# Two gated cross-attention layers with routed expert feed-forward blocks, batch by group

A Trainium2 kernel in raw Bass, and a series of changes to it. Each change is traced through the code, then its result is given.

The kernel handles the batch in 16 groups of four and runs each group through the stages `N`, `L0A`, `Q`, `L0B`, `F0`, `L1`, `R1` and `F1`. `FIRST` and `LAST` are unrolled around a `Fori` loop of 14 trips, and each section mixes stages of neighbouring groups. TensorE writes scores, transposes and projections into the PSUM bank rings `PA` and `PD` and the bank `PM`, while ScalarE, VectorE and GpSimd work on SBUF buffers such as the four-slot ring `er`. Semaphores that only count upwards provide the order between engines: `at(sem, k)` adds k to the number of increments that the table `RAISED` assigns to all earlier stages. A wait therefore means what it says only if the rows of `RAISED` add up to the increments that the engines make.

## The inputs

The reference program's inputs, by name, type and shape:

~~~text
x: float32 [64, 128, 128]
ctx_1024: float32 [64, 120, 128]
mask_BxS2_if1: int32 [64, 120]
g_xattn: float32 [2]
g_ffn: float32 [2]
L0_xattn_ln_gamma: float32 [128]
L0_xattn_ln_beta: float32 [128]
L0_xattn_W_in: float32 [128, 1024]
L0_xattn_W_out: float32 [1024, 128]
L0_xattn_b_out: float32 [128]
L0_ffn_Wg_s: float32 [256, 128]
L0_ffn_Wu_s: float32 [256, 128]
L0_ffn_Wd_s: float32 [128, 256]
L0_ffn_Wg: float32 [8, 256, 128]
L0_ffn_Wu: float32 [8, 256, 128]
L0_ffn_Wd: float32 [8, 128, 256]
L0_ffn_Wr: float32 [8, 128]
L0_ffn_rb: float32 [8]
L1_xattn_Wq: float32 [128, 1024]
L1_xattn_bq: float32 [1024]
L1_xattn_Wk: float32 [128, 1024]
L1_xattn_bk: float32 [1024]
L1_xattn_Wv: float32 [128, 1024]
L1_xattn_bv: float32 [1024]
L1_xattn_Wo: float32 [1024, 128]
L1_xattn_bo: float32 [128]
L1_ffn_gate_w: float32 [8, 128]
L1_ffn_correction_bias: float32 [8]
L1_ffn_Wg: float32 [8, 128, 64]
L1_ffn_Wu: float32 [8, 128, 64]
L1_ffn_Wd: float32 [8, 64, 128]
L1_ffn_Wg_s: float32 [128, 64]
L1_ffn_Wu_s: float32 [128, 64]
L1_ffn_Wd_s: float32 [64, 128]
~~~

## The kernel

This version passes the check below. Parts that the changes do not touch are left out, as marked.

~~~python
from contextlib import ExitStack
import concourse.bass as bass
from concourse import mybir
F32 = mybir.dt.float32
I32 = mybir.dt.int32
ALU = mybir.AluOpType
ACT = mybir.ActivationFunctionType
AX_X = mybir.AxisListType.X
B, S, D = 64, 128, 128
SC = 120
H, DH = 16, 64
HD = H * DH
MT = HD // 128
NB = 4
G = B // NB
T = NB * S
TC = NB * SC
E = 8
I0 = 256
U0 = E + 1
U1 = E // 2 + 1
LN_EPS = 1e-5
COS_EPS = 1e-8
HALF_LOG_COS_EPS = -9.210340371976182
NORM2_MIN = 1e-19
MASKED = -1e30
ROUTE_SCALE = 2.5
HB = 4
BLK = NB * H // HB
A_BANKS, D_BANKS = 4, 3
RING = 4
A_JOBS = {"L0A": 2 + MT + 2 * NB, "L1": 2 + 2 * MT + BLK + 2 * NB, "R1": 1, "F0": 1 + 2 * U0, "F1": U1}
D_JOBS = {"L0A": 2 * NB, "Q": 1, "L0B": BLK + 2 * NB, "L1": 2 * NB + BLK, "F0": 2 * U0 + U0, "F1": U1 + 2 * (U1 - 1) + 1}
M_JOBS = {"L0A": 1, "L0B": 1, "L1": 1, "R1": 1, "F0": 1}
LN1 = {"stat": NB, "aggr": NB, "rstd": 2}
RAISED = {
    "N": {"stat": 2 * NB, "aggr": 2 * NB, "rstd": 9, "xn0": 2 * NB, "x_in": 16, "c_in": 16},
    "L0A": {"vsq": NB, "kn2": NB, "qsq": MT, "nrm": 8, "logs": 2, "vs": NB},
    "Q": {"scr": 16},
    "L0B": LN1 | {"xn1": NB, "zadd": BLK, "tanh": BLK, "res": 1, "zq_in": 16 * BLK // RING, "ab_in": 32 * NB},
    "L1": LN1 | {"xn3": NB, "mask": 2, "rmax": 2 * BLK, "exp": BLK, "rsum": BLK, "pnorm": BLK, "res": 1},
    "F0": LN1 | {"xn2": NB, "route": 7, "gate": 1, "craw_in": 16, "mask_in": 16},
    "R1": {"gate1": 1, "route1": 20},
    "F1": {"out": 16, "added": 3 * 2 * (U1 - 1)},
}
for _s in RAISED:
    RAISED[_s] = RAISED[_s] | {"a_full": A_JOBS.get(_s, 0), "a_done": A_JOBS.get(_s, 0),
                               "d_full": D_JOBS.get(_s, 0), "d_done": D_JOBS.get(_s, 0),
                               "m_full": M_JOBS.get(_s, 0), "m_done": M_JOBS.get(_s, 0)}
FIRST = [("N", 0), ("L0A", 0), ("Q", 0), ("L0B", 0), ("N", 1), ("L0A", 1), ("F0", 0), ("Q", 1)]
LOOP = [("L0B", 1), ("N", 2), ("L1", 0), ("L0A", 2), ("R1", 0), ("F0", 1), ("Q", 2), ("F1", 0)]
LAST = [("L0B", 1), ("L1", 0), ("R1", 0), ("F0", 1), ("F1", 0), ("L1", 1), ("R1", 1), ("F1", 1)]
TRIPS = G - 2
def raised(stages, sem):
    return sum(RAISED[s].get(sem, 0) for s, _ in stages)
class At:
    def __init__(self, section, index, t):
        self.section, self.index, self.t = section, index, t
    def stage(self):
        return self.section[self.index][0]
    def before(self):
        return At(self.section, self.index - 1, self.t)
    def __call__(self, sem, k=0):
        if self.section is FIRST:
            return raised(FIRST[: self.index], sem) + k
        if self.section is LOOP:
            each = raised(LOOP, sem)
            n = raised(FIRST, sem) + raised(LOOP[: self.index], sem) + k
            return self.t * each + n if each else n
        return raised(FIRST, sem) + TRIPS * raised(LOOP, sem) + raised(LAST[: self.index], sem) + k
def run_stages(eng, programs):
    for n, (stage, d) in enumerate(FIRST):
        programs.get(stage, nothing)(d, At(FIRST, n, 0))
    with eng.Fori(0, TRIPS) as t:
        for n, (stage, d) in enumerate(LOOP):
            programs.get(stage, nothing)(t + d, At(LOOP, n, t))
    for n, (stage, d) in enumerate(LAST):
        programs.get(stage, nothing)(TRIPS + d, At(LAST, n, 0))
def nothing(g, at):
    pass
def s_job(n):
    return n + sum(1 for k in range(2 * NB) if 2 * k + 3 < n)
def av_job(k):
    return min(2 * k + 4, BLK) + k
T_LAG, AV_LAG = 4, 6
def t_job(n):
    return 2 + 2 * MT + n + sum(1 for k in range(2 * NB) if 2 * k + 1 + AV_LAG - 1 < n + T_LAG)
def ot_job(k):
    return 2 + 2 * MT + min(2 * k + AV_LAG - T_LAG + 1, BLK) + k
def u0_job(u, half):
    return half if u == 0 else 2 + 3 * (u - 1) + half
def y0_job(u):
    return 3 * u + 4 if u < U0 - 1 else 3 * u + 2
def u1_job(u):
    return (0, 1)[u] if u < 2 else 3 * u - 3
def y1_job(u, part=0):
    if u == 0:
        return 2
    return (3 * u + 1 if u < U1 - 1 else 3 * u) + part
def flamingo_kernel(nc, x, ctx_in, mask, g_xattn, g_ffn, ln_gamma, ln_beta, w_in, w_out, b_out,
                    w0g, w0u, w0d, w0r, r0b, wq, bq, wk, bk, wv, bv, wo, bo,
                    w1r, c1b, w1g, w1u, w1d, w1gs, w1us, w1ds, out, scratch):
    with ExitStack() as ctx:
        def sb(name, shape, dt=F32):
            return ctx.enter_context(nc.sbuf_tensor(name, shape, dt))
        def sem(name):
            return ctx.enter_context(nc.semaphore(name))
# ... lines 108 to 159 left out
        v_sb = sb("v_sb", [SC, NB, HD])
        qsq = sb("qsq", [128, 2, T])
        n2 = sb("n2", [128, 2, NB * H])
        lg2 = sb("lg2", [128, 2, NB * H])
        rn0 = sb("rn0", [128, 2, NB * H])
        nw = sb("nw", [128, 2, NB * H])
        nw2 = sb("nw2", [128, 2, NB * H])
        qrow = sb("qrow", [128, 2, NB * H])
        qrowT = sb("qrowT", [128, 128])
        zk = sb("zk", [SC, NB * H])
        rkh = sb("rkh", [SC, NB * H])
        er = sb("er", [128, RING, HB * S])
        pT_hid = sb("pT_hid", [128, RING * HB * S])
        pT = pT_hid[0:SC, :].rearrange("p (r h q) -> p r h q", r=RING, h=HB)
        hid = pT_hid[:].rearrange("p (u r t) -> p u r t", u=2, r=2)
        ab = sb("ab", [128, 2, NB, S])
        oT = sb("oT", [128, 2, NB, S])
        rmx = sb("rmx", [128, RING, HB])
        nmx = sb("nmx", [128, RING, HB])
        rsm = sb("rsm", [128, RING, HB])
        rrc = sb("rrc", [128, RING, HB])
        vsq = sb("vsq", [SC, HD])
        sg = oT[:].rearrange("p a b q -> p a (b q)")
        lgt = sb("lgt", [128, NB, E])
        gth = sb("gth", [128, NB, E])
        lgt1 = sb("lgt1", [128, NB, E])
        gth1 = sb("gth1", [128, NB, E])
        prob = sb("prob", [128, NB, E])
        prob1 = sb("prob1", [128, NB, E])
        biased = sb("biased", [128, NB, E])
        gsum = sb("gsum", [128, NB, E // 2])
        gsel = sb("gsel", [128, NB, E // 2])
        choice = sb("choice", [128, NB, E])
        cmp_a = sb("cmp_a", [128, NB, E, E])
        cmp_b = sb("cmp_b", [128, NB, E, E])
        rank = sb("rank", [128, NB, E])
        wsel = sb("wsel", [128, NB, E])
# ... lines 197 to 200 left out
        PA = ctx.enter_context(nc.psum_tensor("PA", [128, A_BANKS, 512], F32))
        PD = ctx.enter_context(nc.psum_tensor("PD", [128, D_BANKS, 512], F32))
        PM = ctx.enter_context(nc.psum_tensor("PM", [128, 512], F32))
# ... lines 204 to 209 left out
        gated = sem("gated")
        scaled = sem("scaled")
        bvb = sem("bvb")
        bias1_full = sem("bias1_full")
        a_full, a_done = sem("a_full"), sem("a_done")
        d_full, d_done = sem("d_full"), sem("d_done")
        m_full, m_done = sem("m_full"), sem("m_done")
        x_loaded, c_loaded = sem("x_loaded"), sem("c_loaded")
        craw_loaded, mask_loaded = sem("craw_loaded"), sem("mask_loaded")
        stat, aggr, rstd = sem("stat"), sem("aggr"), sem("rstd")
        xn0_ready, xn1_ready, xn2_ready, xn3_ready = sem("xn0_ready"), sem("xn1_ready"), sem("xn2_ready"), sem("xn3_ready")
        vsq_ready, kn2_ready, qsq_ready = sem("vsq_ready"), sem("kn2_ready"), sem("qsq_ready")
        nrm, logs, scr_written = sem("nrm"), sem("logs"), sem("scr_written")
        zq_loaded = [sem(f"zq_loaded{i}") for i in range(RING)]
        ab_loaded = [sem(f"ab_loaded{i}") for i in range(2)]
        zadd, vs_ready, tanh_ready = sem("zadd"), sem("vs_ready"), sem("tanh_ready")
        res = sem("res")
        mask_ready = sem("mask_ready")
        rmax, exp_ready, rsum, pnorm = sem("rmax"), sem("exp_ready"), sem("rsum"), sem("pnorm")
        route, gate_ready, route1, gate1_ready = sem("route"), sem("gate_ready"), sem("route1"), sem("gate1_ready")
        added = sem("added")
        out_written = sem("out_written")
        x_g = x.rearrange("(g b) s d -> g s b d", b=NB)
        c_g = ctx_in.rearrange("(g b) s d -> g s b d", b=NB)
        out_g = out.rearrange("(g b) s d -> g s b d", b=NB)
        mask_g = mask.rearrange("(g b) s -> g (b s)", b=NB)
        SMALL = [(gamma_sb[:], ln_gamma.rearrange("(p a) -> p a", a=1)), (beta_sb[:], ln_beta.rearrange("(p a) -> p a", a=1)),
                 (gates_in[:, 0:2], g_xattn.rearrange("(a n) -> a n", a=1).broadcast_to([128, 2])),
                 (gates_in[:, 2:4], g_ffn.rearrange("(a n) -> a n", a=1).broadcast_to([128, 2])),
                 (bias0_sb[:], b_out.rearrange("(a n) -> a n", a=1).broadcast_to([128, D])),
                 (bias1_sb[:], bo.rearrange("(a n) -> a n", a=1).broadcast_to([128, D])),
                 (r0b_sb[:], r0b.rearrange("(a n) -> a n", a=1).broadcast_to([128, E])),
                 (c1b_sb[:], c1b.rearrange("(a n) -> a n", a=1).broadcast_to([128, E])),
                 (bq_sb[:], bq), (bk_sb[:], bk), (bv_sb[:], bv), (w0r_sb[:], w0r), (w1r_sb[:], w1r)]
        N_SMALL = 16 * len(SMALL)
        N_FFN1 = 16 * 9
        block = ctx.enter_context(nc.Block())
        @block.sync
        def _(sp):
            for dst, src in SMALL:
                sp.dma_start(dst, src).then_inc(w_small, 16)
            def s_n(g, at):
                if at.index:
                    sp.wait_ge(res, at("res"))
                sp.dma_start(x_in[:], x_g[g]).then_inc(x_loaded, 16)
                sp.dma_start(c_in[:], c_g[g]).then_inc(c_loaded, 16)
            def load_logs(g, n):
                sp.dma_start(er[0:SC, n % RING, :].rearrange("p (h q) -> p h q", h=HB),
                             scratch[g, n * HB:(n + 1) * HB, :].unsqueeze(0)
                             .broadcast_to([SC, HB, S])).then_inc(zq_loaded[n % RING], 16)
            def s_l0a(g, at):
                if at.section is FIRST and at.index == 1:
# ... lines 262 to 276 left out
            def s_q(g, at):
                sp.wait_ge(d_done, at("d_done", 1))
                sp.dma_start(scratch[g], qrowT[:]).then_inc(scr_written, 16)
                sp.wait_ge(scr_written, at("scr", 16))
                for n in range(RING):
                    load_logs(g, n)
            def s_l0b(g, at):
                for k in range(2 * NB):
                    if k >= 2:
                        sp.wait_ge(d_done, at("d_done", av_job(k - 2) + 1))
                    rows = scratch[g, NB * H + k * 8:NB * H + k * 8 + 8, :].rearrange("(m r) q -> r m q", r=2)
                    for p in range(2):
                        sp.dma_start(ab[64 * p:64 * p + 64, k % 2, :, :],
                                     rows[p].unsqueeze(0).broadcast_to([64, NB, S])).then_inc(ab_loaded[k % 2], 16)
                    for n in (2 * k + RING, 2 * k + RING + 1):
                        if n < BLK:
                            sp.wait_ge(d_done, at("d_done", s_job(n - RING) + 1))
                            load_logs(g, n)
            def s_f0(g, at):
                if at.section is not FIRST:
                    sp.wait_ge(mask_ready, at("mask"))
                    sp.wait_ge(a_done, at("a_done"))
                sp.dma_start(c_raw[:], c_g[g]).then_inc(craw_loaded, 16)
                sp.dma_start(mask_in[:], mask_g[g].rearrange("(a n) -> a n", a=1).broadcast_to([128, TC])).then_inc(mask_loaded, 16)
            def s_f1(g, at):
                sp.wait_ge(d_done, at("d_done", D_JOBS["F1"]))
                sp.dma_start(out_g[g], y_out[:]).then_inc(out_written, 16)
# ... lines 304 to 306 left out
        N_CONST = 16
        @block.gpsimd
        def _(pool):
# ... lines 310 to 328 left out
            def rstd_of(at, k, n, src, dst, parts=128):
                pool.tensor_tensor(rst[0:parts, dst, :], src, eps4[0:parts, :], ALU.add).then_inc(rstd, 1)
                pool.wait_ge(rstd, at("rstd", k + 1))
                pool.tensor_tensor(rst[0:parts, dst, :], rst[0:parts, dst, :], minus_half[0:parts, :], ALU.pow).then_inc(rstd, 1)
# ... lines 333 to 345 left out
            def p_ln(at, slot):
                pool.wait_ge(aggr, at("aggr", NB))
                rstd_of(at, 0, 2, mv[:, (slot - 3) * NB:(slot - 2) * NB, 1], slot)
            def p_l0a(g, at):
                for m in range(MT):
                    pool.wait_ge(a_done, at("a_done", 2 + m + 1))
                    if m >= 2:
                        pool.wait_ge(a_full, at("a_full", 2 + m + 2))
                    pool.tensor_tensor(qsq[:, m % 2, :], qT[:, m, :], qT[:, m, :], ALU.mult).then_inc(qsq_ready, 1)
                pool.wait_ge(nrm, at("nrm", 7))
                pool.wait_ge(a_done, at("a_done", A_JOBS["L0A"]))
                for b in range(NB):
                    val = v_sb[:, b, :].rearrange("p (h d) -> p h d", h=H)
                    pool.tensor_tensor(val, val, rkh[:, b * H:(b + 1) * H].unsqueeze(2).broadcast_to([SC, H, DH]),
                                       ALU.mult).then_inc(vs_ready, 1)
            def p_l0b(g, at):
                pool.wait_ge(nrm, at("nrm"))
                for n in range(BLK):
                    pool.wait_ge(zq_loaded[n % RING], at("zq_in", 16 * (n // RING + 1)))
                    blk = er[0:SC, n % RING, :].rearrange("p (h q) -> p h q", h=HB)
                    pool.tensor_tensor(blk, blk, zk[:, n * HB:(n + 1) * HB].unsqueeze(2).broadcast_to([SC, HB, S]),
                                       ALU.add).then_inc(zadd, 1)
                p_ln(at, 5)
            def p_l1(g, at):
                for n in range(BLK):
                    blk = er[:, n % RING, 0:HB * SC].rearrange("p (h k) -> p h k", h=HB)
                    pool.wait_ge(rsum, at("rsum", n + 1))
                    pool.tensor_tensor(blk, blk, rrc[:, n % RING, :].unsqueeze(2).broadcast_to([128, HB, SC]),
                                       ALU.mult).then_inc(pnorm, 1)
                p_ln(at, 6)
            def p_f0(g, at):
                p_ln(at, 7)
            run_stages(pool, {"N": p_n, "L0A": p_l0a, "L0B": p_l0b, "L1": p_l1, "F0": p_f0})
        @block.scalar
        def _(act):
            act.wait_ge(w_small, N_SMALL)
            nc.scalar.activation(gates[:], gates_in[:], ACT.Tanh).then_inc(gated, 1)
            def bank(at, k):
                act.wait_ge(a_full, at("a_full", k + 1))
                return PA[:, k % A_BANKS, :]
            def a_l0a(g, at):
                nc.scalar.activation(xT[:], bank(at, 0), ACT.Identity, bias=beta_sb[:, 0:1],
                                     scale=gamma_sb[:, 0:1]).then_inc(a_done, 1)
                nc.scalar.activation(cT[:], bank(at, 1)[:, 0:TC].rearrange("p (b k) -> p b k", b=NB), ACT.Identity,
                                     bias=beta_sb[:, 0:1], scale=gamma_sb[:, 0:1]).then_inc(a_done, 1)
                def square(b):
                    act.wait_ge(d_done, at("d_done", 2 * b + 2))
                    if b >= 1:
                        act.wait_ge(kn2_ready, at("kn2", b))
                    nc.scalar.activation(vsq[:], v_sb[:, b, :], ACT.Square).then_inc(vsq_ready, 1)
                for m in range(MT):
# ... lines 397 to 400 left out
                for j in range(2 * NB):
# ... lines 402 to 404 left out
                    nc.scalar.activation(kz[64:128, b, t0:t0 + 4, 1, :], src[64:128], ACT.Copy).then_inc(a_done, 1)
                act.wait_ge(nrm, at("nrm", 2))
                nc.scalar.activation(lg2[:], n2[:], ACT.Ln).then_inc(logs, 1)
                act.wait_ge(logs, at("logs", 1))
                nc.scalar.activation(rn0[:], lg2[:], ACT.Exp, scale=-0.5).then_inc(logs, 1)
            def a_l0b(g, at):
                for n in range(BLK):
                    act.wait_ge(zadd, at("zadd", n + 1))
                    nc.scalar.activation(er[0:SC, n % RING, :], er[0:SC, n % RING, :], ACT.Tanh).then_inc(tanh_ready, 1)
            def a_l1(g, at):
                act.wait_ge(w_small, N_SMALL)
                nc.scalar.activation(xT[:], bank(at, 0), ACT.Copy).then_inc(a_done, 1)
                nc.scalar.activation(cT[:], bank(at, 1)[:, 0:TC].rearrange("p (b k) -> p b k", b=NB),
                                     ACT.Copy).then_inc(a_done, 1)
                for m in range(MT):
                    nc.scalar.activation(qT[:, m, :], bank(at, 2 + 2 * m), ACT.Identity,
                                         bias=bq_sb[:, m:m + 1]).then_inc(a_done, 1)
                    src = bank(at, 3 + 2 * m)[:, 0:TC].rearrange("p (b k) -> p b k", b=NB)
                    nc.scalar.activation(kz[0:64, :, m, 0, :], src[0:64], ACT.Identity, bias=bk_sb[0:64, m:m + 1])
                    nc.scalar.activation(kz[64:128, :, m, 1, :], src[64:128], ACT.Identity,
                                         bias=bk_sb[64:128, m:m + 1]).then_inc(a_done, 1)
                for s in range(BLK + AV_LAG):
                    if 1 <= s <= BLK:
                        n = s - 1
                        act.wait_ge(rmax, at("rmax", 2 * n + 2))
                        for i in range(HB):
                            row = er[:, n % RING, i * SC:(i + 1) * SC]
                            last = nc.scalar.activation(row, row, ACT.Exp, bias=nmx[:, n % RING, i:i + 1], scale=DH ** -0.5,
                                                        accum_out=rsm[:, n % RING, i:i + 1])
                        last.then_inc(exp_ready, 1)
                    if T_LAG <= s < BLK + T_LAG:
                        n = s - T_LAG
                        nc.scalar.activation(pT[:, n % RING, :, :], bank(at, t_job(n))[0:SC, :].rearrange(
                            "p (h q) -> p h q", h=HB), ACT.Copy).then_inc(a_done, 1)
                    if s >= AV_LAG and (s - AV_LAG) % 2 == 0:
                        k = (s - AV_LAG) // 2
                        nc.scalar.activation(oT[:, k % 2, :, :], bank(at, ot_job(k)).rearrange("p (m q) -> p m q", m=NB),
                                             ACT.Copy).then_inc(a_done, 1)
            def a_f0(g, at):
                nc.scalar.activation(xTf[:], bank(at, 0), ACT.Copy).then_inc(a_done, 1)
                act.wait_ge(m_done, at("m_done", 1))
                nc.scalar.activation(gth[:], lgt[:], ACT.Tanh, scale=0.5).then_inc(gate_ready, 1)
                for j in range(2 * U0):
                    if j >= 2:
                        act.wait_ge(d_done, at("d_done", u0_job((j - 2) // 2, j % 2) + 1))
                    nc.scalar.activation(sg[:, j % 2, :], bank(at, 1 + j), ACT.Silu).then_inc(a_done, 1)
            def a_r1(g, at):
                nc.scalar.activation(xT3[:], bank(at, 0), ACT.Copy).then_inc(a_done, 1)
                act.wait_ge(m_done, at("m_done", 1))
                nc.scalar.activation(gth1[:], lgt1[:], ACT.Tanh, scale=0.5).then_inc(gate1_ready, 1)
            def a_f1(g, at):
                for j in range(U1):
                    if j >= 2:
                        act.wait_ge(d_done, at("d_done", u1_job(j - 2) + 1))
                    parts = 64 if j == 0 else 128
                    nc.scalar.activation(sg[0:parts, j % 2, :], bank(at, j)[0:parts, :], ACT.Silu).then_inc(a_done, 1)
            run_stages(act, {"L0A": a_l0a, "L0B": a_l0b, "L1": a_l1, "R1": a_r1, "F0": a_f0, "F1": a_f1})
        @block.vector
        def _(dve):
# ... lines 464 to 466 left out
            nc.vector.tensor_scalar(wout_sb[:], wout_sb[:], gates[:, 0:1], 0.5, ALU.mult, ALU.mult).then_inc(scaled, 1)
            nc.vector.tensor_scalar(bias0_sb[:], bias0_sb[:], gates[:, 0:1], None, ALU.mult).then_inc(scaled, 1)
            nc.vector.tensor_scalar(bias1_sb[:], bias1_sb[:], gates[:, 1:2], None, ALU.mult).then_inc(scaled, 1)
            def scale_ffn0():
                dve.wait_ge(w_ffn0, 48)
                nc.vector.tensor_scalar(w0d_sb[:], w0d_sb[:], gates[:, 2:3], None, ALU.mult).then_inc(scaled, 1)
            def scale_rest():
                dve.wait_ge(w_attn1, 64)
                nc.vector.tensor_scalar(wo_sb[:], wo_sb[:], gates[:, 1:2], None, ALU.mult).then_inc(scaled, 1)
                for m in range(MT):
                    nc.vector.tensor_copy(oT[:].rearrange("p a b q -> p (a b) q")[:, m, :],
                                          bv_sb[:, m:m + 1].broadcast_to([128, 128])).then_inc(bvb, 1)
                dve.wait_ge(w_ffn1, 16 * 7)
                nc.vector.tensor_scalar(w1d_sb[:], w1d_sb[:], gates[:, 3:4], None, ALU.mult).then_inc(scaled, 1)
                dve.wait_ge(bias1_full, 1)
                nc.vector.tensor_tensor(bias1_sb[:], PM[:, 0:D], bias1_sb[:], ALU.add).then_inc(scaled, 1)
            def bank(at, k):
                dve.wait_ge(d_full, at("d_full", k + 1))
                return PD[:, k % D_BANKS, :]
            def row_stats(at, k, src, slot, parts):
                for b in range(NB):
                    nc.vector.bn_stats(stats[0:parts, slot + b, :], src[:, b, :]).then_inc(stat, 1)
                dve.wait_ge(stat, at("stat", k + NB))
                nc.vector.tensor_copy(held[0:parts, :], stats[0:parts, slot, 0:1])
                for b in range(NB):
                    nc.vector.bn_aggr(mv[0:parts, slot + b, :], stats[0:parts, slot + b, :]).then_inc(aggr, 1)
            def normalise(src, dst, slot, r, parts, ready):
                for b in range(NB):
                    nc.vector.tensor_scalar(dst[:, b, :], src[:, b, :], mv[0:parts, slot + b, 0:1],
                                            rst[0:parts, r, b:b + 1], ALU.subtract, ALU.mult).then_inc(ready, 1)
            def v_n(g, at):
                dve.wait_ge(x_loaded, at("x_in", 16))
                row_stats(at, 0, x_in, 0, 128)
                dve.wait_ge(c_loaded, at("c_in", 16))
                row_stats(at, NB, c_in, NB, SC)
                if at.index:
                    finish_norm(at.before(), x1, xn["F0"], 5, xn1_ready)
                dve.wait_ge(rstd, at("rstd", 7))
                normalise(x_in, xn["L0A"], 0, 3, 128, xn0_ready)
                dve.wait_ge(rstd, at("rstd", 9))
                normalise(c_in, c_in, NB, 4, SC, xn0_ready)
            def v_l0a(g, at):
                def key_norms(b):
                    dve.wait_ge(vsq_ready, at("vsq", b + 1))
                    nc.vector.tensor_reduce(nw[0:SC, 1, b * H:(b + 1) * H],
                                            vsq[:].rearrange("p (h d) -> p h d", h=H), AX_X, ALU.add).then_inc(kn2_ready, 1)
                for j in range(2 * NB):
                    b, half = j // 2, j % 2
# ... lines 515 to 521 left out
                dve.wait_ge(kn2_ready, at("kn2", NB))
                nc.vector.tensor_scalar(n2[0:SC, 1, :], nw[0:SC, 1, :], NORM2_MIN, None, ALU.max).then_inc(nrm, 1)
                dve.wait_ge(m_full, at("m_full", 1))
                nc.vector.tensor_scalar(n2[:, 0, :], PM[:, 0:NB * H], NORM2_MIN, None, ALU.max).then_inc(m_done, 1)
                dve.wait_ge(m_done, at("m_done", 1))
                nc.vector.tensor_scalar(nw[:], n2[:], -0.5, None, ALU.mult).then_inc(nrm, 1)
                dve.wait_ge(logs, at("logs", 2))
                dve.wait_ge(nrm, at("nrm", 2))
                nc.vector.tensor_tensor(nw2[:], rn0[:], rn0[:], ALU.mult).then_inc(nrm, 1)
                dve.wait_ge(nrm, at("nrm", 3))
                nc.vector.tensor_tensor(nw2[:], nw2[:], nw[:], ALU.mult).then_inc(nrm, 1)
                nc.vector.tensor_scalar(qrow[:, 0, :], lg2[:, 0, :], 0.25, None, ALU.mult).then_inc(nrm, 1)
                dve.wait_ge(nrm, at("nrm", 5))
                nc.vector.scalar_tensor_tensor(qrow[:, 1, :], nw2[:, 0, :], 1.5, rn0[:, 0, :], ALU.add, ALU.mult).then_inc(nrm, 1)
                nc.vector.scalar_tensor_tensor(rkh[:], nw2[0:SC, 1, :], 1.5, rn0[0:SC, 1, :], ALU.add, ALU.mult).then_inc(nrm, 1)
                nc.vector.tensor_scalar(zk[:], lg2[0:SC, 1, :], 0.25, -HALF_LOG_COS_EPS, ALU.mult, ALU.add).then_inc(nrm, 1)
            def residual(at, src, bias, dst):
                dve.wait_ge(m_full, at("m_full", 1))
                nc.vector.tensor_tensor(dst[:], PM[:].rearrange("p (b d) -> p b d", b=NB), src[:], ALU.add).then_inc(m_done, 1)
                dve.wait_ge(m_done, at("m_done", 1))
                nc.vector.tensor_tensor(dst[:], dst[:], bias[:].unsqueeze(1).broadcast_to([128, NB, D]), ALU.add).then_inc(res, 1)
                dve.wait_ge(res, at("res", 1))
            def finish_norm(at, src, dst, r, ready):
                dve.wait_ge(rstd, at("rstd", 2))
                normalise(src, dst, (r - 3) * NB, r, 128, ready)
            def v_l0b(g, at):
                dve.wait_ge(scaled, 3)
                for s in range(BLK + 4):
                    if s < BLK:
                        dve.wait_ge(tanh_ready, at("tanh", s + 1))
                        nc.vector.scalar_tensor_tensor(pT[:, s % RING, :, :].rearrange("p h q -> p (h q)"),
                                                       er[0:SC, s % RING, :], 1.0, bank(at, s_job(s))[0:SC, :],
                                                       ALU.add, ALU.mult).then_inc(d_done, 1)
                    if s >= 3 and s % 2 == 1 and (s - 3) // 2 < 2 * NB:
                        k = (s - 3) // 2
# ... lines 557 to 563 left out
            def v_l1(g, at):
# ... lines 565 to 567 left out
                dve.wait_ge(mask_loaded, at("mask_in"))
                nc.vector.tensor_scalar(maskb[:].rearrange("p b k -> p (b k)"), mask_in[:], 0.0, MASKED,
                                        ALU.is_equal, ALU.mult).then_inc(mask_ready, 1)
                dve.wait_ge(mask_ready, at("mask", 1))
                nc.vector.tensor_tensor(maskb[:], maskb[:], causal[:].unsqueeze(1).broadcast_to([128, NB, SC]),
                                        ALU.add).then_inc(mask_ready, 1)
                dve.wait_ge(mask_ready, at("mask", 2))
                for s in range(BLK + 2):
                    if s < BLK:
                        n, b = s, s * HB // H
                        blk = er[:, n % RING, 0:HB * SC].rearrange("p (h k) -> p h k", h=HB)
                        if n >= RING:
                            dve.wait_ge(a_full, at("a_full", t_job(n - RING) + 1))
                        nc.vector.tensor_tensor(blk, bank(at, 2 * NB + n)[:, 0:HB * SC].rearrange("p (h k) -> p h k", h=HB),
                                                maskb[:, b, :].unsqueeze(1).broadcast_to([128, HB, SC]),
                                                ALU.add).then_inc(d_done, 1)
                        dve.wait_ge(d_done, at("d_done", 2 * NB + n + 1))
                        nc.vector.tensor_reduce(rmx[:, n % RING, :], blk, AX_X, ALU.max).then_inc(rmax, 1)
                        dve.wait_ge(rmax, at("rmax", 2 * n + 1))
                        nc.vector.tensor_scalar(nmx[:, n % RING, :], rmx[:, n % RING, :], -DH ** -0.5, None, ALU.mult).then_inc(rmax, 1)
                    if s >= 2:
                        n = s - 2
                        dve.wait_ge(exp_ready, at("exp", n + 1))
                        nc.vector.reciprocal(rrc[:, n % RING, :], rsm[:, n % RING, :]).then_inc(rsum, 1)
                residual(at, x2, bias1_sb, x3)
                row_stats(at, 0, x3, 3 * NB, 128)
                if at.section is LAST:
                    finish_norm(at, x3, xn["F1"], 6, xn3_ready)
            def ranks(done, name, at, k, scores, tri, n, beats, ties):
                mine = scores[:, :, 0:n].unsqueeze(3).broadcast_to([128, NB, n, n])
                other = scores[:, :, 0:n].unsqueeze(2).broadcast_to([128, NB, n, n])
                tri_b = tri[:].unsqueeze(1).broadcast_to([128, NB, n, n])
                nc.vector.tensor_tensor(beats, other, mine, ALU.is_gt).then_inc(done, 1)
                nc.vector.tensor_tensor(ties, other, mine, ALU.is_ge).then_inc(done, 1)
                dve.wait_ge(done, at(name, k + 2))
                nc.vector.tensor_tensor(ties, ties, tri_b, ALU.mult).then_inc(done, 1)
                dve.wait_ge(done, at(name, k + 3))
                nc.vector.tensor_tensor(beats, beats, ties, ALU.max).then_inc(done, 1)
                dve.wait_ge(done, at(name, k + 4))
                nc.vector.tensor_reduce(rank[:, :, 0:n], beats, AX_X, ALU.add).then_inc(done, 1)
                dve.wait_ge(done, at(name, k + 5))
            pairs = biased[:].rearrange("p b (n r) -> p b n r", r=2)
            def flat(tile):
                return tile[:].rearrange("p b e -> p (b e)")
            def router0(at):
                dve.wait_ge(gate_ready, at("gate", 1))
                nc.vector.tensor_scalar(prob[:], gth[:], 0.5, 0.5, ALU.mult, ALU.add).then_inc(route, 1)
                dve.wait_ge(route, at("route", 1))
                ranks(route, "route", at, 1, prob, before, E, cmp_a[:], cmp_b[:])
                nc.vector.scalar_tensor_tensor(flat(cw0), flat(rank), 2.0, flat(prob), ALU.is_lt, ALU.mult).then_inc(route, 1)
                dve.wait_ge(route, at("route", 7))
            def router1(at):
                dve.wait_ge(gate1_ready, at("gate1", 1))
                nc.vector.tensor_scalar(prob1[:], gth1[:], 0.5, 0.5, ALU.mult, ALU.add).then_inc(route1, 1)
                dve.wait_ge(route1, at("route1", 1))
                nc.vector.tensor_tensor(biased[:], prob1[:], c1b_sb[:].unsqueeze(1).broadcast_to([128, NB, E]),
                                        ALU.add).then_inc(route1, 1)
                dve.wait_ge(route1, at("route1", 2))
                nc.vector.tensor_tensor(gsum[:], pairs[:, :, :, 0], pairs[:, :, :, 1], ALU.add).then_inc(route1, 1)
                dve.wait_ge(route1, at("route1", 3))
            def router1_groups(at):
                ranks(route1, "route1", at, 3, gsum, before4, E // 2, cmp_a[:, :, 0:E // 2, 0:E // 2], cmp_b[:, :, 0:E // 2, 0:E // 2])
                nc.vector.tensor_scalar(gsel[:], rank[:, :, 0:E // 2], 2.0, None, ALU.is_lt).then_inc(route1, 1)
                dve.wait_ge(route1, at("route1", 9))
                nc.vector.tensor_tensor(choice[:].rearrange("p b (n r) -> p b n r", r=2), pairs,
                                        gsel[:].unsqueeze(3).broadcast_to([128, NB, E // 2, 2]), ALU.mult).then_inc(route1, 1)
                dve.wait_ge(route1, at("route1", 10))
            def router1_experts(at):
                ranks(route1, "route1", at, 10, choice, before, E, cmp_a[:], cmp_b[:])
                nc.vector.scalar_tensor_tensor(flat(wsel), flat(rank), 4.0, flat(prob1), ALU.is_lt, ALU.mult).then_inc(route1, 1)
                dve.wait_ge(route1, at("route1", 16))
                nc.vector.tensor_reduce(wsum[:], wsel[:], AX_X, ALU.add).then_inc(route1, 1)
                dve.wait_ge(route1, at("route1", 17))
                nc.vector.tensor_scalar(wrec[:], wsum[:], 1e-20, 1 / ROUTE_SCALE, ALU.add, ALU.mult).then_inc(route1, 1)
                dve.wait_ge(route1, at("route1", 18))
                nc.vector.reciprocal(wsum[:], wrec[:]).then_inc(route1, 1)
# ... lines 644 to 647 left out
            def v_f0(g, at):
# ... lines 649 to 651 left out
                nc.vector.tensor_tensor(lgt[:], PM[:, 0:NB * E].rearrange("p (b e) -> p b e", b=NB),
                                        r0b_sb[:].unsqueeze(1).broadcast_to([128, NB, E]), ALU.add).then_inc(m_done, 1)
                for u in range(U0 + 1):
                    if u < U0:
# ... lines 656 to 663 left out
                    if u >= 1:
                        y = bank(at, y0_job(u - 1)).rearrange("p (b d) -> p b d", b=NB)
                        if u == 1:
                            nc.vector.tensor_tensor(x2[:], y, x1[:], ALU.add).then_inc(d_done, 1)
                        else:
                            e = u - 2
                            dve.wait_ge(d_done, at("d_done", y0_job(e) + 1))
                            for b in range(NB):
                                add = nc.vector.scalar_tensor_tensor(x2[:, b, :], y[:, b, :], cw0[:, b, e:e + 1],
                                                                     x2[:, b, :], ALU.mult, ALU.add)
                            add.then_inc(d_done, 1)
                dve.wait_ge(d_done, at("d_done", D_JOBS["F0"]))
                row_stats(at, 0, x2, 4 * NB, 128)
                if at.section is LAST:
                    finish_norm(at, x2, xn["L1"], 7, xn2_ready)
            def v_q(g, at):
                nc.vector.tensor_copy(qrowT[:], bank(at, 0)[:, 0:128]).then_inc(d_done, 1)
                if at.before().stage() == "F0":
                    finish_norm(at.before(), x2, xn["L1"], 7, xn2_ready)
                if at.section is FIRST and at.index > 2:
                    scale_rest()
            def v_r1(g, at):
                dve.wait_ge(m_full, at("m_full", 1))
                nc.vector.tensor_copy(lgt1[:], PM[:, 0:NB * E].rearrange("p (b e) -> p b e", b=NB)).then_inc(m_done, 1)
            def v_f1(g, at):
                for u in range(U1 + 1):
# ... lines 690 to 694 left out
                    if u == 1:
# ... lines 696 to 700 left out
                        store_taken(g, at)
                        nc.vector.tensor_tensor(y_out[:], y, x3[:], ALU.add).then_inc(d_done, 1)
                    if u >= 2:
                        for part in range(2):
# ... lines 705 to 716 left out
            def store_taken(g, at):
                dve.wait_ge(out_written, at("out"))
            run_stages(dve, {"N": v_n, "L0A": v_l0a, "Q": v_q, "L0B": v_l0b, "L1": v_l1, "R1": v_r1, "F0": v_f0, "F1": v_f1})
        @block.tensor
        def _(pe):
            def a_bank(at, k, needs=0):
                if k == 0:
                    if not (at.section is FIRST and at.index == 1):
                        pe.wait_ge(a_done, at("a_done"))
                elif max(k - A_BANKS + 1, needs) > 0:
                    pe.wait_ge(a_done, at("a_done", max(k - A_BANKS + 1, needs)))
                return PA[:, k % A_BANKS, :]
            def d_bank(at, k, needs=0):
                if k == 0:
                    if not (at.section is FIRST and at.index == 1):
                        pe.wait_ge(d_done, at("d_done"))
                elif max(k - D_BANKS + 1, needs) > 0:
                    pe.wait_ge(d_done, at("d_done", max(k - D_BANKS + 1, needs)))
                return PD[:, k % D_BANKS, :]
            def m_bank(at):
                if not (at.section is FIRST and at.index == 1):
                    pe.wait_ge(m_done, at("m_done"))
                return PM
            def turn_tiles(at, k, src, parts, width):
                dst = a_bank(at, k)
                for b in range(NB):
                    last = pe.transpose(dst[:, b * width:b * width + width], src[:, b, :], ident[0:parts, 0:parts])
                last.then_inc(a_full, 1)
            def head_norms(at, m):
                if m == 0:
                    m_bank(at)
                pe.wait_ge(qsq_ready, at("qsq", m + 1))
                for b in range(NB):
                    last = pe.matmul(PM[:, b * H + 2 * m:b * H + 2 * m + 2], qsq[:, m % 2, b * S:(b + 1) * S], halves[:],
                                     start=True, stop=True)
                if m == MT - 1:
                    last.then_inc(m_full, 1)
            def values(at, k, weights):
                b, half = k // 2, k % 2
                pe.matmul(d_bank(at, k)[0:SC, :], cT[:, b, :], weights[:, half * 512:half * 512 + 512],
                          start=True, stop=True).then_inc(d_full, 1)
# ... lines 758 to 794 left out
            def attention_out(dst, k):
                b = k // 2
                for i in range(8):
                    h = 8 * (k % 2) + i
                    last = pe.matmul(dst[64 * (i % 2):64 * (i % 2) + 64, (i // 2) * S:(i // 2 + 1) * S],
                                     v_sb[:, b, h * DH:(h + 1) * DH], pT[:, (2 * k + i // 4) % RING, i % 4, :],
                                     start=True, stop=True)
                return last
            def project_out(k, weights):
                b, half = k // 2, k % 2
                for i in range(4):
                    last = pe.matmul(PM[:, b * D:(b + 1) * D], oT[:, k % 2, i, :], weights[:, 4 * half + i, :],
                                     start=(half == 0 and i == 0), stop=(half == 1 and i == 3))
                return last
# ... lines 809 to 834 left out
            def t_l1(g, at):
# ... lines 836 to 845 left out
                for s in range(BLK + AV_LAG + 2):
# ... lines 847 to 856 left out
                    if T_LAG <= s < BLK + T_LAG:
                        n = s - T_LAG
                        dst = a_bank(at, t_job(n))
                        pe.wait_ge(pnorm, at("pnorm", n + 1))
                        for i in range(HB):
                            last = pe.transpose(dst[0:SC, i * S:(i + 1) * S], er[:, n % RING, i * SC:(i + 1) * SC], ident[:])
# ... lines 863 to 875 left out
            def router(at, xT_of, weights):
                m_bank(at)
                for b in range(NB):
                    last = pe.matmul(PM[:, b * E:(b + 1) * E], xT_of[:, b * S:(b + 1) * S], weights[:], start=True, stop=True)
                last.then_inc(m_full, 1)
# ... lines 881 to 902 left out
            def t_r1(g, at):
                pe.wait_ge(xn3_ready, at("xn3"))
                turn_tiles(at, 0, xn["F1"], 128, S)
                pe.wait_ge(a_done, at("a_done", 1))
                router(at, xT3, w1r_sb)
# ... lines 908 to 928 left out
def kernel(**inputs):
# ... lines 930 to 934 left out
    def rows(a):
        return a.reshape(MT, 128, -1).transpose(1, 0, 2)
    def pairs(a):
        return a.transpose(1, 0, 2).reshape(D, E // 2, 128)
    def up0(routed, shared):
        return _np.concatenate([routed, shared[None]]).transpose(2, 0, 1)
# ... lines 941 to 958 left out
    args = {k: nc.dram_tensor(k, a.shape, _mybir.dt.from_np(a.dtype), kind="ExternalInput").ap() for k, a in arrays.items()}
    out = nc.dram_tensor("out", (B, S, D), F32, kind="ExternalOutput").ap()
    scratch = nc.dram_tensor("scratch", (G, 128, 128), F32, kind="Internal").ap()
# ... lines 962 to 965 left out
~~~

## The check

Each version is built for the chip and then run in the instruction-level simulator with its race detector on. The run must end, and the outputs must be finite and agree with the reference within bounds. A version can fail by a data race (a PSUM bank conflict among them), a semaphore race, a deadlock, NaN or inf, wrong values, a read of memory that it has not written, or a refusal by the build. The simulator fills memory that was never written with NaN and refuses most reads of bytes that still belong to an earlier tile.

## Change 1, to the kernel above

~~~diff
--- before.py
+++ after.py
@@ -38,7 +38,7 @@
     "L0A": {"vsq": NB, "kn2": NB, "qsq": MT, "nrm": 8, "logs": 2, "vs": NB},
     "Q": {"scr": 16},
     "L0B": LN1 | {"xn1": NB, "zadd": BLK, "tanh": BLK, "res": 1, "zq_in": 16 * BLK // RING, "ab_in": 32 * NB},
-    "L1": LN1 | {"xn3": NB, "mask": 2, "rmax": 2 * BLK, "exp": BLK, "rsum": BLK, "pnorm": BLK, "res": 1},
+    "L1": LN1 | {"xn3": NB, "mask": 2, "rmax": BLK, "sub": BLK, "exp": BLK, "rsum": 2 * BLK, "pnorm": BLK, "res": 1},
     "F0": LN1 | {"xn2": NB, "route": 7, "gate": 1, "craw_in": 16, "mask_in": 16},
     "R1": {"gate1": 1, "route1": 20},
     "F1": {"out": 16, "added": 3 * 2 * (U1 - 1)},
@@ -225,7 +225,7 @@
         zadd, vs_ready, tanh_ready = sem("zadd"), sem("vs_ready"), sem("tanh_ready")
         res = sem("res")
         mask_ready = sem("mask_ready")
-        rmax, exp_ready, rsum, pnorm = sem("rmax"), sem("exp_ready"), sem("rsum"), sem("pnorm")
+        rmax, sub, exp_ready, rsum, pnorm = sem("rmax"), sem("sub"), sem("exp_ready"), sem("rsum"), sem("pnorm")
         route, gate_ready, route1, gate1_ready = sem("route"), sem("gate_ready"), sem("route1"), sem("gate1_ready")
         added = sem("added")
         out_written = sem("out_written")
@@ -367,11 +367,18 @@
                                        ALU.add).then_inc(zadd, 1)
                 p_ln(at, 5)
             def p_l1(g, at):
-                for n in range(BLK):
-                    blk = er[:, n % RING, 0:HB * SC].rearrange("p (h k) -> p h k", h=HB)
-                    pool.wait_ge(rsum, at("rsum", n + 1))
-                    pool.tensor_tensor(blk, blk, rrc[:, n % RING, :].unsqueeze(2).broadcast_to([128, HB, SC]),
-                                       ALU.mult).then_inc(pnorm, 1)
+                for s in range(BLK + 2):
+                    if s < BLK:
+                        blk = er[:, s % RING, 0:HB * SC].rearrange("p (h k) -> p h k", h=HB)
+                        pool.wait_ge(rmax, at("rmax", s + 1))
+                        pool.tensor_tensor(blk, blk, rmx[:, s % RING, :].unsqueeze(2).broadcast_to([128, HB, SC]),
+                                           ALU.subtract).then_inc(sub, 1)
+                    if s >= 2:
+                        n = s - 2
+                        blk = er[:, n % RING, 0:HB * SC].rearrange("p (h k) -> p h k", h=HB)
+                        pool.wait_ge(rsum, at("rsum", 2 * n + 2))
+                        pool.tensor_tensor(blk, blk, rrc[:, n % RING, :].unsqueeze(2).broadcast_to([128, HB, SC]),
+                                           ALU.mult).then_inc(pnorm, 1)
                 p_ln(at, 6)
             def p_f0(g, at):
                 p_ln(at, 7)
@@ -426,12 +433,9 @@
                 for s in range(BLK + AV_LAG):
                     if 1 <= s <= BLK:
                         n = s - 1
-                        act.wait_ge(rmax, at("rmax", 2 * n + 2))
-                        for i in range(HB):
-                            row = er[:, n % RING, i * SC:(i + 1) * SC]
-                            last = nc.scalar.activation(row, row, ACT.Exp, bias=nmx[:, n % RING, i:i + 1], scale=DH ** -0.5,
-                                                        accum_out=rsm[:, n % RING, i:i + 1])
-                        last.then_inc(exp_ready, 1)
+                        act.wait_ge(sub, at("sub", n + 1))
+                        nc.scalar.activation(er[:, n % RING, 0:HB * SC], er[:, n % RING, 0:HB * SC], ACT.Exp,
+                                             scale=DH ** -0.5).then_inc(exp_ready, 1)
                     if T_LAG <= s < BLK + T_LAG:
                         n = s - T_LAG
                         nc.scalar.activation(pT[:, n % RING, :, :], bank(at, t_job(n))[0:SC, :].rearrange(
@@ -583,11 +587,12 @@
                                                 ALU.add).then_inc(d_done, 1)
                         dve.wait_ge(d_done, at("d_done", 2 * NB + n + 1))
                         nc.vector.tensor_reduce(rmx[:, n % RING, :], blk, AX_X, ALU.max).then_inc(rmax, 1)
-                        dve.wait_ge(rmax, at("rmax", 2 * n + 1))
-                        nc.vector.tensor_scalar(nmx[:, n % RING, :], rmx[:, n % RING, :], -DH ** -0.5, None, ALU.mult).then_inc(rmax, 1)
                     if s >= 2:
                         n = s - 2
+                        blk = er[:, n % RING, 0:HB * SC].rearrange("p (h k) -> p h k", h=HB)
                         dve.wait_ge(exp_ready, at("exp", n + 1))
+                        nc.vector.tensor_reduce(rsm[:, n % RING, :], blk, AX_X, ALU.add).then_inc(rsum, 1)
+                        dve.wait_ge(rsum, at("rsum", 2 * n + 1))
                         nc.vector.reciprocal(rrc[:, n % RING, :], rsm[:, n % RING, :]).then_inc(rsum, 1)
                 residual(at, x2, bias1_sb, x3)
                 row_stats(at, 0, x3, 3 * NB, 128)
~~~

In `L1`, GpSimd now subtracts `rmx` from each `er` block, ScalarE takes one `Exp` per block without bias or accumulator, and VectorE computes `rsm` itself. Two things are to be checked: whether the waits on `rmax`, `sub`, `exp_ready`, `rsum` and `pnorm` can all be met in each engine's program order, and whether every slot of `er`, `rmx` and `rsm` is rewritten only after its last reader finishes.

Counting from each stage's base, VectorE step s reduces block s into `rmx` (`rmax` s+1), then waits for `exp_ready` s-1 and raises `rsum` to 2(s-2)+2. That `Exp` waits for `sub` s-1, raised at step s-2 of `p_l1` after `rmax` s-1. The `a_full` wait for block s-4 needs `pnorm` s-3, which Pool raises at step s-2 once VectorE's step s-2 has raised `rsum`. Both of these VectorE waits reach back to an earlier VectorE step. One `L1` makes 16, 16, 16, 32 and 16 increments on `rmax`, `sub`, `exp_ready`, `rsum` and `pnorm`, exactly the row, so later bases agree.

Block n of `er` is last read by its transposes; the add of block n+4 waits for `t_job(n)` on `a_full`. `rmx` is last read by the subtraction, which precedes `exp_ready` n+1, awaited at step n+2; the rewrite is at step n+4. `rsm` is last read by `reciprocal`, which follows the sum through `rsum` 2n+1. Its rewrite at step n+6 follows step n+4's `a_full`, hence `pnorm` n+1 and `rsum` 2n+2. After the final blocks, `residual` waits for `m_full`.

Verdict: it passes the check.

Result: the version passed the check.

## Change 2, to the kernel above

~~~diff
--- before.py
+++ after.py
@@ -38,7 +38,7 @@
     "L0A": {"vsq": NB, "kn2": NB, "qsq": MT, "nrm": 8, "logs": 2, "vs": NB},
     "Q": {"scr": 16},
     "L0B": LN1 | {"xn1": NB, "zadd": BLK, "tanh": BLK, "res": 1, "zq_in": 16 * BLK // RING, "ab_in": 32 * NB},
-    "L1": LN1 | {"xn3": NB, "mask": 2, "rmax": 2 * BLK, "exp": BLK, "rsum": BLK, "pnorm": BLK, "res": 1},
+    "L1": LN1 | {"xn3": NB, "mask": 2, "rmax": BLK, "sub": BLK, "exp": BLK, "rsum": 2 * BLK, "pnorm": BLK, "res": 1},
     "F0": LN1 | {"xn2": NB, "route": 7, "gate": 1, "craw_in": 16, "mask_in": 16},
     "R1": {"gate1": 1, "route1": 20},
     "F1": {"out": 16, "added": 3 * 2 * (U1 - 1)},
~~~

The `L1` row of `RAISED` now lists `rmax` as `BLK`, `rsum` as `2 * BLK` and a new entry `sub`, while the engine programs stay as they are. Two things are to be checked: whether the base that `at("rmax", ...)` gives to each later `L1` equals the increments already made on `rmax`, and whether `p_l1`'s wait on `rsum` in each later `L1` names a reachable count.

`v_l1` raises `rmax` twice per block, at `tensor_reduce` and at the `tensor_scalar` into `nmx`: 32 times per `L1`, where the row now says 16. `FIRST` holds no `L1`, so in trip t `at("rmax", k)` is 16t + k. Trip 0 is exact. In trip 1 the count already stands at 32, yet `a_l1` asks only for 16 + 2 = 18 before the first `Exp` of block 0, so that wait passes at once.

This `Exp` rewrites slot 0 of `er` in place. VectorE's mask add writes the same slot; its `bank` call waits for `d_full`, which speaks for TensorE's scores, and the `a_full` wait is skipped because n = 0 is below `RING`. Neither write is ordered after the other: a data race on `er`.

`rsum` is raised once per block, 16 per `L1`, against 32 in the row. In trip 1 `p_l1` first waits for 33, while 16 + 16 = 32 is all that can come. That stall would stop VectorE only at block 4, whose `a_full` needs `pnorm`, so block 0's race is met first.

Verdict: it fails with a data race.

Result: the version failed with a data race.

~~~text
RaceCondition: Single-core race (core 0)
WRITE(er) without proper synchronization with prior op WRITE(er) which is Activation instruction #333, but this WRITE is only synchronized with Activation instructions through #332.
Prior Instruction I-1357 : ACT Activation wait:S[rmax]>=R[Activation_tmp_1354] out=[dt.float32@er_set:[[2048, 128], [1, 120]], dt.float32@rsm_set:[[16, 128], [1, 1]]] in=[dt.float32@er_set:[[2048, 128], [1, 120]], dt.float32@nmx_set:[[16, 128], [1, 1]], 0.125, 0] func=ActivationFunctionType.Exp 
Current Instruction I-2999 : DVE TensorTensor wait:S[d_full]>=R[DVE_tmp_2996] out=[dt.float32@er_set:[[2048, 128], [1, 480]]] in=[dt.float32@PD_set+1024:[[1536, 128], [1, 480]], dt.float32@maskb_set:[[480, 128], [0, 4], [1, 120]]] op=AluOpType.add  update:S[d_done]++1
~~~

## Change 3, on top of change 1

This one passes the check and is taken as given; later changes start from it.

~~~diff
--- before.py
+++ after.py
@@ -175,7 +175,6 @@
         ab = sb("ab", [128, 2, NB, S])
         oT = sb("oT", [128, 2, NB, S])
         rmx = sb("rmx", [128, RING, HB])
-        nmx = sb("nmx", [128, RING, HB])
         rsm = sb("rsm", [128, RING, HB])
         rrc = sb("rrc", [128, RING, HB])
         vsq = sb("vsq", [SC, HD])
~~~

## Change 4, on top of change 3

~~~diff
--- before.py
+++ after.py
@@ -38,7 +38,7 @@
     "L0A": {"vsq": NB, "kn2": NB, "qsq": MT, "nrm": 8, "logs": 2, "vs": NB},
     "Q": {"scr": 16},
     "L0B": LN1 | {"xn1": NB, "zadd": BLK, "tanh": BLK, "res": 1, "zq_in": 16 * BLK // RING, "ab_in": 32 * NB},
-    "L1": LN1 | {"xn3": NB, "mask": 2, "rmax": BLK, "sub": BLK, "exp": BLK, "rsum": 2 * BLK, "pnorm": BLK, "res": 1},
+    "L1": LN1 | {"xn3": NB, "mask": 2, "rmax": 2 * BLK, "exp": BLK, "rsum": BLK, "pnorm": BLK, "res": 1},
     "F0": LN1 | {"xn2": NB, "route": 7, "gate": 1, "craw_in": 16, "mask_in": 16},
     "R1": {"gate1": 1, "route1": 20},
     "F1": {"out": 16, "added": 3 * 2 * (U1 - 1)},
~~~

The `L1` row of `RAISED` now lists `rmax` as `2 * BLK` and `rsum` as `BLK` and has no `sub` entry, while the engine programs stay as they are. Two things are to be checked: whether the counts of `rmax` that `p_l1` waits for in each later `L1` are reached, and whether `at("sub", n + 1)` in `a_l1` stands for the current stage's subtraction in every `L1`.

`v_l1` raises `rmax` once per block, at `tensor_reduce`, so 16 times per `L1`; the row now says 32. In trip 1 the first wait of `p_l1` therefore asks for 32 + 1 = 33, while the count enters at 16 and can end at 32. Pool never makes that trip's subtractions, nor any `pnorm`. VectorE feels this only at block 4, whose add waits on `a_full` for the transpose of block 0 and so on `pnorm`. The adds of blocks 0 to 3 need nothing from `p_l1`, so this deadlock is not met first.

With no `sub` entry, `raised(LOOP, sem)` is 0 and `return self.t * each + n if each else n` drops the trip: `at("sub", n + 1)` is n + 1 in every trip. Trip 0 left `sub` at 16. In trip 1 the `Exp` of block 0 waits for 1 and passes on the old count, rewriting slot 0 of `er`. VectorE's mask add of block 0 writes that slot; its own wait is on `d_full` alone, since n = 0 is below `RING`. `d_full` reports TensorE's scores, not this `Exp`, so the two writes to `er` race.

Verdict: it fails with a data race.

Result: the version failed with a data race.

~~~text
RaceCondition: Single-core race (core 0)
WRITE(er) without proper synchronization with prior op WRITE(er) which is Activation instruction #285, but this WRITE is only synchronized with Activation instructions through #284.
Prior Instruction I-1485 : ACT Activation wait:S[sub]>=1 out=[dt.float32@er_set:[[2048, 128], [1, 480]]] in=[dt.float32@er_set:[[2048, 128], [1, 480]], 0, 0.125, 0] func=ActivationFunctionType.Exp  update:S[exp_ready]++1
Current Instruction I-2969 : DVE TensorTensor wait:S[d_full]>=R[DVE_tmp_2966] out=[dt.float32@er_set:[[2048, 128], [1, 480]]] in=[dt.float32@PD_set+1024:[[1536, 128], [1, 480]], dt.float32@maskb_set:[[480, 128], [0, 4], [1, 120]]] op=AluOpType.add  update:S[d_done]++1
~~~
